# A change to a kernel

A Trainium2 kernel in raw Bass. Each change is traced through the code before it is run; then its result is given, and at the end why.

## The inputs

From the reference program:

~~~python
kernel_name = 'mk_vit_tower_postln_d2_tok_img768_r4_66b065'
~~~

The reference program's inputs, by name, type and shape:

~~~text
x: float32 [32, 3, 84, 84]
L0_tok_conv_w: float32 [192, 3, 16, 16]
L0_tok_conv_b: float32 [192]
L0_tok_pos_table: float32 [1024, 192]
L0_attn_Wq: float32 [192, 48]
L0_attn_Wkv: float32 [192, 384]
L0_attn_Wproj: float32 [192, 192]
L0_attn_bproj: float32 [192]
L0_ffn_Wg: float32 [192, 8]
L0_ffn_W1: float32 [8, 192, 768]
L0_ffn_b1: float32 [8, 768]
L0_ffn_W2: float32 [8, 768, 192]
L0_ffn_b2: float32 [8, 192]
L1_attn_Wq: float32 [192, 384]
L1_attn_Wk: float32 [192, 384]
L1_attn_Wv: float32 [192, 192]
L1_attn_lambda_p: float32 [12, 1, 1]
L1_attn_Wo: float32 [192, 192]
L1_attn_bo: float32 [192]
L1_ffn_Wg: float32 [8, 192]
L1_ffn_bg: float32 [8]
L1_ffn_Wqkv: float32 [576, 192]
L1_ffn_bqkv: float32 [576]
L1_ffn_Wproj: float32 [192, 192]
L1_ffn_bproj: float32 [192]
L1_ffn_A: float32 [8, 16, 192]
L1_ffn_ba: float32 [8, 16]
L1_ffn_Bm: float32 [8, 576, 16]
L1_ffn_bb: float32 [8, 576]
~~~

## The kernel

This version passes the check below. Parts that the changes do not touch are left out, as marked.

~~~python
from contextlib import ExitStack
import concourse.bass as bass
from concourse import mybir
F32 = mybir.dt.float32
F32R = mybir.dt.float32r
I32 = mybir.dt.int32
ALU = mybir.AluOpType
ACT = mybir.ActivationFunctionType
AX = mybir.AxisListType
B, CIN, IMG, PATCH = 32, 3, 84, 16
SIDE = 32
NB = IMG // PATCH
N = NB * NB
T = B * N
C = 192
CA, CB = 128, C - 128
KP = CIN * PATCH * PATCH
KCH = KP // 128
TT = (T + 127) // 128
TP = TT * 128
PAIRS = (TT + 1) // 2
IG = 4
G = B // IG
GT = IG * N
HALF = T // 2
EPS = 1e-5
E, HID = 8, 768
# ... lines 28 to 33 left out
WBUF, XBUF, YBUF = 4, 4, 3
TAILR = 80
WCOLS = HID + HC * C
H0, D0 = 8, 24
HG0 = H0 // 2
CH = HG0 * D0
KV = 2 * 128 + C
H1, D1 = 12, 16
HQ = 4
R = 16
ADAPT = 2.0
CONSTS = [("ident", 128), ("mask1", HQ), ("expert_rows", 128), ("iota8", E)]
MOEC = [("tri", 128), ("every", 128), ("iota128", 128), ("thr", THR), ("before", (E + 1) * E * THR), ("over", E),
        ("iota_blk", NBLK), ("ids", 2 * PICKS), ("spare_row", NBLK)]
W0A = [("wkv0", KV), ("wq0", 128), ("wp0", 2 * C), ("wg0", E)]
W0B = [("wkv0", KV), ("wq0", 128), ("bp0", C), ("wg0", E), ("b2", C)]
W1A = [("wq1", 2 * C), ("wk1", 2 * C), ("wv1", C), ("wo1", C), ("lam", H1), ("wa2", 128),
       ("wqkv", 3 * C), ("wg2", E), ("wbm", 3 * C), ("wp2", C)]
W1B = [("wq1", 2 * C), ("wk1", 2 * C), ("wv1", C), ("wo1", C), ("wg2", E), ("wa2", 128), ("wqkv", 3 * C), ("wp2", C)]
def rows(t):
    return min(128, T - 128 * t)
def view(ap, dims):
    return bass.AP(tensor=ap.tensor, offset=ap.offset, ap=[list(ap.ap[0])] + [list(d) for d in dims])
def build(nc, io):
    with ExitStack() as ctx:
        def sb(name, shape, dt=F32, scope=ctx):
            return scope.enter_context(nc.sbuf_tensor(name, shape, dt))
        def sem(name):
            return ctx.enter_context(nc.semaphore(name))
        ps = ctx.enter_context(nc.psum_tensor("ps", [128, 8, 512], F32))
        consts = sb("consts", [128, sum(w for _, w in CONSTS)])
        w0a, w0b = (sb(n, [r, sum(w for _, w in cols)]) for n, r, cols in (("w0a", 128, W0A), ("w0b", CB + 1, W0B)))
        w1a, w1b = (sb(n, [r, sum(w for _, w in cols)]) for n, r, cols in (("w1a", 128, W1A), ("w1b", 104, W1B)))
        def col(pack, cols, name, r0=0, r1=None):
            at = 0
            for n, width in cols:
                if n == name:
                    return pack[r0:r1 if r1 else pack.shape[0], at:at + width]
                at += width
# ... lines 73 to 92 stand in the diff
        wa2a, wa2b = col(w1a, W1A, "wa2"), col(w1b, W1B, "wa2", 0, CB + 1)
        wqkva, wqkvb = col(w1a, W1A, "wqkv"), col(w1b, W1B, "wqkv")
        wbm = col(w1a, W1A, "wbm")
        at_v = sum(w for _, w in W1A[:6]) + 2 * C
        wvg2a = w1a[:, at_v:at_v + C + E]
        wp2a, wp2b = col(w1a, W1A, "wp2"), col(w1b, W1B, "wp2", 0, CB + 1)
# ... lines 99 to 101 left out
        x_tok = sb("x_tok", [128, TT, C])
# ... lines 103 to 107 left out
        xa = sb("xa", [CA, TP])
        xb = sb("xb", [CB + 1, TP])
        xpa = sb("xpa", [CA, 32 * B])
        xpb = sb("xpb", [104, 32 * B])
        gate_w = sb("gate_w", [128, 8, G, E])
        gate_s = sb("gate_s", [128, 6, G])
# ... lines 114 to 121 stand in the diff
        o0 = sb("o0", [128, 2 * T], scope=early)
        s0 = sb("s0", [128, 2, 16, D0], scope=early)
        e0 = sb("e0", [128, 2, 16, D0], scope=early)
        a0T = sb("a0T", [128, 16, 128], scope=early)
        early.close()
# ... lines 127 to 140 left out
        oa = sb("oa", [CA, T], scope=late)
# ... lines 142 to 148 left out
        with ExitStack() as first:
            pat = sb("pat", [128, KCH, T + C], scope=first)
            pos_sel = sb("pos_sel", [N + 1, C + T], scope=first)
# ... lines 152 to 160 left out
        in_row = sb("in_row", [128, PICKS, 128], F32R, scope=ffn)
# ... lines 162 to 171 left out
        xs = sb("xs", [128, XBUF, C], scope=ffn)
        xga = sb("xga", [CA, 2, 128], scope=ffn)
        xgb = sb("xgb", [CB + 1, 2, 128], scope=ffn)
        hid = sb("hid", [128, 2, HID], scope=ffn)
        ys = sb("ys", [128, YBUF, C], scope=ffn)
        y2 = sb("y2", [128, TT, TOPK, C], scope=ffn)
        ffn.close()
        k_bd = sb("k_bd", [128, 3, HQ, T])
# ... lines 180 to 186 stand in the diff
        wlate_in = sem("wlate_in")
        moec_in = sem("moec_in")
        w_in = [sem(f"w_in{b}") for b in range(WBUF)]
        rows_out = sem("rows_out")
        gathered = [sem(f"gathered{b}") for b in range(XBUF)]
# ... lines 192 to 194 left out
        pool_set = sem("pool_set")
        vbd_zero = sem("vbd_zero")
        conv_done = sem("conv_done")
        x0_act, x0_dve = sem("x0_act"), sem("x0_dve")
        xT_ready = sem("xT_ready")
        xa_done, xb_done = sem("xa_done"), sem("xb_done")
        kv_ready = sem("kv_ready")
        kv_act, kv_dve = sem("kv_act"), sem("kv_dve")
        q0_ready = sem("q0_ready")
# ... lines 204 to 208 left out
        proj_ready = sem("proj_ready")
# ... lines 210 to 213 left out
        x_cast, x_split, x_twice = sem("x_cast"), sem("x_split"), sem("x_twice")
# ... lines 215 to 219 left out
        onehot_ready, ids_ready = sem("onehot_ready"), sem("ids_ready")
        from_ready, to_ready, expert_ready = sem("from_ready"), sem("to_ready"), sem("expert_ready")
        blk_gate_ready, slot_gate_ready, slot_gate_done = sem("blk_gate_ready"), sem("slot_gate_ready"), sem("slot_gate_done")
        xs_turned, xg_done = sem("xs_turned"), sem("xg_done")
# ... lines 224 to 228 left out
        v_ready, v_act, v_dve = sem("v_ready"), sem("v_act"), sem("v_dve")
# ... lines 230 to 233 left out
        ce_ready, ha_ready, ha_done, hw_done = sem("ce_ready"), sem("ha_ready"), sem("ha_done"), sem("hw_done")
# ... lines 235 to 237 left out
        def tok_bank(first, t):
            return ps[0:rows(t), first + t // 2, (t % 2) * C:(t % 2) * C + C]
        def spread(dst, src, j):
            whole = 512 // N
            cut = 512 - whole * N
            if j == 0:
                return [(view(dst[:, 0:1], [[32, whole], [1, N]]), view(src[:, 0:1], [[N, whole], [1, N]])),
                        (dst[:, 32 * whole:32 * whole + cut], src[:, whole * N:512])]
            rest = N - cut
            return [(dst[:, 32 * whole + cut:32 * whole + N], src[:, 0:rest]),
                    (view(dst[:, 32 * (whole + 1):32 * (whole + 1) + 1], [[32, B - whole - 1], [1, N]]),
                     view(src[:, rest:rest + 1], [[N, B - whole - 1], [1, N]]))]
        def dense(x):
            return x.rearrange("p (b n) -> p b n", n=N)
        def unpadded(x):
            return view(x[:, 0:1], [[32, B], [1, N]])
        QK_ORDER = [("q", 0), ("k", 0), ("q", 1), ("k", 1), ("k", 2), ("q", 2)]
        def adapted(n):
            return view(hwT[:, 512 * n:512 * n + 1], [[32, B // 2], [1, N]])
# ... lines 257 to 263 left out
        def queries_out(quad):
            par, a = quad // 2, quad % 2
            r = slice(32 * quad, 32 * quad + 32)
            return (q0[r, par, a, :, :].rearrange("p (n b) t -> p n b t", n=2),
# ... lines 268 to 274 stand in the diff
                first = (2 * h + a) * N
                for r in range(4):
                    n0 = (r - first) % 4
                    count = len(range(n0, N, 4))
                    src = ps[32 * h:32 * h + 32, O0_BANK[half], a * N + n0:a * N + n0 + 1]
                    at = 2 * HALF * half + (first + n0) // 4
                    dst = o0[32 * r:32 * r + 32, at:at + 1]
                    pairs.append((view(dst, [[16 * N, 2], [2 * N, B // 4], [1, count]]),
                                  view(src, [[512, 2], [2 * N, B // 4], [4, count]])))
# ... lines 284 to 287 left out
        def _(sp):
# ... lines 289 to 294 left out
            load(consts[:, :], io["consts"], const_in)
            load(w0a[:, :], io["w0a"], w0_in)
            load(w0b[:, :], io["w0b"], w0_in)
# ... lines 298 to 306 left out
            load(w1a[:, :], io["w1a"], wlate_in)
            load(w1b[:, :], io["w1b"], wlate_in)
            for p in range(PAIRS):
                t0, t1 = 2 * p, min(2 * p + 2, TT)
                sp.wait_ge(x_ready, t1)
                n = rows(t0)
                load(io["x_rows"][128 * t0:128 * t0 + n * (t1 - t0), :].rearrange("(t p) c -> p t c", p=n), x_tok[0:n, t0:t1, :], rows_out)
# ... lines 314 to 321 left out
            for p in range(PAIRS):
                for t in range(2 * p, min(2 * p + 2, TT)):
                    for k in range(TOPK):
                        r0 = T * k + 128 * t
                        load(y2[0:rows(t), t, k, :], io["y_rows"][r0:r0 + rows(t), :], y2_in[p])
            for t in range(TT):
                sp.wait_ge(x_ready, 3 * TT + t + 1)
                load(io["out"][128 * t:128 * t + rows(t), :], x_tok[0:rows(t), t, :], out_sent)
            sp.wait_ge(out_sent, 16 * TT)
        @block.gpsimd
        def _(pool):
            count = {}
            def fill(ap, value, s):
                pool.memset(ap, value).then_inc(s, 1)
                count[s] = count.get(s, 0) + 1
                pool.wait_ge(s, count[s])
            fill(xpa[:, :], 0.0, pool_set)
            fill(xpb[:, :], 0.0, pool_set)
            fill(xa[:, T:TP], 0.0, pool_set)
# ... lines 341 to 347 stand in the diff
            fill(xpb[CB:CB + 1, :], 1.0, pool_set)
            def rsqrt(layer):
                for pair in range(PAIRS):
                    ts = slice(2 * pair, min(2 * pair + 2, TT))
                    pool.wait_ge(veps_ready, PAIRS * layer + pair + 1)
                    pool.tensor_tensor(rstd[:, ts], veps[:, ts], neg_half[:, ts], ALU.pow).then_inc(rstd_ready, 1)
# ... lines 354 to 359 stand in the diff
            fill(ob[CB:CB + 1, :], 1.0, vbd_zero)
            fill(hwT[:, :], 0.0, vbd_zero)
            fill(lam[:, :, :, :], 1.0, vbd_zero)
            pool.wait_ge(wqk_cast, 2)
            pool.tensor_tensor(wqk_lo[:, :], wqk1a, wqk_hi[:, :].bitcast(F32), ALU.subtract).then_inc(wqk_split, 1)
            pool.wait_ge(wqk_split, 1)
            pool.tensor_tensor(wqk_tail[CB:128, :], wqk1b, wqk_tail[0:CB, :].bitcast(F32), ALU.subtract).then_inc(wqk_split, 1)
            pool.wait_ge(wqk_split, 2)
            def gather(j):
                b = j % XBUF
                if j >= XBUF:
                    pool.wait_ge(xs_turned, j - XBUF + 1)
                pool.indirect_dma_start(xs[:, b, :], None, io["x_rows"], bass.IndirectOffsetOnAxis(from_row[:, j:j + 1], 0)).then_inc(gathered[b], 16)
# ... lines 373 to 378 left out
            for j in range(XBUF):
                gather(j)
            pool.wait_ge(to_ready, 1)
            for j in range(NBLK):
                if j + XBUF < NBLK:
                    gather(j + XBUF)
                scatter(j)
            pool.wait_ge(y_ready, y_uses(NBLK - 1) + 1)
            fill(qT[:, :, T:T + 8], 0.0, vbd_zero)
            rsqrt(1)
            pool.wait_ge(xb_done, 6)
            pool.tensor_copy(dense(xt_hi[CB:128, :]), unpadded(xpb[0:CB, :])).then_inc(x_twice, 1)
# ... lines 391 to 397 stand in the diff
        @block.tensor
        def _(pe):
            def keep_busy(bank, n, width=128):
                for _ in range(n):
                    pe.matmul(ps[:, bank, 0:width], ident, w1a[:, 0:width] if width > 128 else ident, start=True, stop=True)
            def to_channels(layer, first):
                spare = {0: None, 1: [7] * 4, 2: [3, 3, 3, 0], 3: [4] * 4}[layer]
                for t in range(TT):
                    n = rows(t)
                    at = 128 * (t % 4)
                    if layer and t % 2 == 0:
                        keep_busy(spare[t // 2], 2)
                    if layer:
                        pe.wait_ge(x_ready, (layer - 1) * TT + t + 1)
# ... lines 412 to 418 stand in the diff
                return view(x[:, 32 * (B // 2) * n:32 * (B // 2) * n + 1], [[32, B // 2], [1, N]])
            for k in range(KCH):
                pe.wait_ge(patch_in[k], 16)
                for t in range(TT):
                    pe.matmul(tok_bank(0, t), pat[:, k, 128 * t:128 * t + rows(t)], pat[:, k, T:],
                              start=(k == 0 and t % 2 == 0), stop=False, skip_group_check=True)
            pe.wait_ge(const_in, 32)
            for t in range(TT):
                pe.matmul(tok_bank(0, t), sel[:, 128 * t:128 * t + rows(t)], posb,
                          start=False, stop=True, skip_group_check=True).then_inc(conv_done, 1)
            to_channels(0, 4)
            pe.wait_ge(w0_in, 32)
            pe.wait_ge(pool_set, PREP)
            for g in range(G):
                half = 1 if GT * (g + 1) <= 512 else 2
                pe.wait_ge(xa_done, half)
                pe.wait_ge(xb_done, half)
# ... lines 436 to 446 stand in the diff
                for j in range(4):
                    mm = pe.transpose(ps[:, 4 + r % 2, 128 * j:128 * j + 128],
                                      a0[:, r % 2, j // 2, 2 * (j % 2):2 * (j % 2) + 2, :, :], ident)
                mm.then_inc(a0T_ready, 1)
            def keys_by_values(r):
                wait(pe, s0_act, r)
                wait(pe, s0_dve, r)
# ... lines 454 to 461 stand in the diff
                if r == 0:
                    pe.wait_ge(q0_act, 1)
                    pe.wait_ge(q0_dve, 1)
                if r == 2:
# ... lines 466 to 472 left out
            pe.wait_ge(kv_act, 4)
            pe.wait_ge(kv_dve, 4)
            for step in range(6):
                if step < 4:
                    keys_by_values(step)
                if step >= 3:
# ... lines 479 to 488 stand in the diff
                else:
                    pe.wait_ge(o0_act, 2)
# ... lines 491 to 498 stand in the diff
                if t in (0, 4):
                    pe.wait_ge(xa_done, 3 if t == 0 else 4)
# ... lines 501 to 507 stand in the diff
                for out, tok in halves:
                    pe.matmul(out, w_hi, x_hi[:, tok], start=True, stop=False)
                    pe.matmul(out, w_hi, x_lo[:, tok], start=False, stop=False)
# ... lines 511 to 517 stand in the diff
            M = lambda t, n: gate_w[0:n, 6, t, :]
            pe.matmul(ps[:, 5, 0:E * (TT - 1)], tri, gate_w[:, 6, 0:TT - 1, :], start=True, stop=False, skip_group_check=True)
            n = rows(TT - 1)
            pe.matmul(ps[:, 5, E * (TT - 1):E * TT], tri[0:n, :], M(TT - 1, n), start=False, stop=False, skip_group_check=True)
            for t in range(TT):
                n = rows(t)
                left = TT - t
                mm = pe.matmul(ps[:, 5, E * (t + 1):E * (TT + 1)].rearrange("p (t e) -> p t e", e=E), every[0:n, :], view(M(t, n), [[0, left], [1, E]]),
                               start=False, stop=(t == TT - 1), skip_group_check=True)
            mm.then_inc(ranks_ready, 1)
            pe.wait_ge(gates_ready, 1)
            for t in range(TT):
                n = rows(t)
                mm = pe.transpose(ps[0:E, t // 4, 128 * (t % 4):128 * (t % 4) + n], gates[0:n, t, :], ident[0:n, 0:n])
            mm.then_inc(gT_ready, 1)
            pe.wait_ge(onehot_ready, 1)
            for i in range(PICKS):
                n = rows(i % TT)
# ... lines 536 to 538 left out
            for i in range(PICKS):
                n = rows(i % TT)
                mm = pe.matmul(ps[:, 7, 0:NBLK], in_row[0:n, i, :].bitcast(F32), blk_gate[0:n, i, :], start=(i == 0), stop=(i == PICKS - 1))
            mm.then_inc(slot_gate_ready, 1)
            def turn_rows(j):
                pe.wait_ge(gathered[j % XBUF], 16 * (j // XBUF + 1))
# ... lines 545 to 551 stand in the diff
                pe.wait_ge(w_in[b], 32 * (j // WBUF + 1))
                if j == 0:
                    pe.wait_ge(gT_done, 1)
                wait(pe, hid_done, j - 1)
                for k in range(HC):
                    out = ps[:, z_bank(j) + k // 4, 128 * (k % 4):128 * (k % 4) + 128]
                    pe.matmul(out, w1t[:, b, 128 * k:128 * k + 128], xga[:, j % 2, :], start=True, stop=False)
                    mm = pe.matmul(out, w1u[0:CB + 1, b, 128 * k:128 * k + 128], xgb[:, j % 2, :], start=False, stop=True)
# ... lines 560 to 572 left out
            def bias_out(p, use):
                pe.wait_ge(*Y_ENDS[use - 2])
                for t in range(2 * p, min(2 * p + 2, TT)):
                    mm = pe.matmul(ps[0:rows(t), Y_BANK[use % 2], C * (t % 2):C * (t % 2) + C], gatesT[:, 128 * t:128 * t + rows(t)], b2r,
                                   start=(t % 2 == 0), stop=True, skip_group_check=True)
# ... lines 578 to 589 left out
            def values(gs, terms, start, stop):
                for g in gs:
                    for n, (x, w) in enumerate(terms):
                        mm = pe.matmul(ps[:, 4 + g // 2, 256 * (g % 2):256 * (g % 2) + C], padded(x, g), w,
                                       start=(start and n == 0 and g % 2 == 0), stop=(stop and n == len(terms) - 1), skip_group_check=True)
                return mm
# ... lines 596 to 601 left out
            def attention(call, slots, wa, wb):
# ... lines 603 to 606 left out
                def scores(g):
                    for bank, slot, row, stack in slots:
                        for i in range(IG):
                            tok = GT * g + N * i
# ... lines 611 to 614 left out
                def turn(g):
# ... lines 616 to 619 left out
                    for b in range(3):
                        mm = pe.transpose(ps[:, 4, 128 * b:128 * b + 128], p1[:, g % 2, b, :, :], ident[:, :])
                    mm.then_inc(p1T_ready, 1)
                def times_v(g):
# ... lines 624 to 627 left out
                    for b in range(3):
                        for i in range(IG):
                            rr = 64 * (b % 2)
                            col = (128 if b == 2 else 0) + N * i
                            mm = pe.matmul(ps[rr:rr + 64, 5, col:col + N], v_bd[:, IG * g + i, b, :],
                                           p1T[:, g % 2, b, 32 * i:32 * i + N], start=True, stop=True)
                    mm.then_inc(o1_ready, 1)
                def project(t):
# ... lines 636 to 638 left out
                    cols = slice(128 * t, 128 * t + rows(t))
                    out = ps[0:rows(t), PROJ_BANKS[t // 2], (t % 2) * C:(t % 2) * C + C]
                    pe.matmul(out, oa[:, cols], wa, start=True, stop=False)
                    pe.matmul(out, ob[:, cols], wb, start=False, stop=True).then_inc(proj_ready, 1)
                for step in range(G + 3):
                    if 2 <= step < G + 2:
                        pe.wait_ge(s1_shifted, G * call + step - 1)
                    if 0 < step < G + 2:
                        keep_busy(2 * (step % 2), 2, 384)
# ... lines 648 to 657 left out
                    if last_group(t) + 4 > G + 2:
                        project(t)
            QK_JOBS = [6, 9]
            to_channels(2, 4)
            pe.wait_ge(xa_done, 6)
# ... lines 663 to 670 stand in the diff
            for n_job, (kind, stack) in enumerate(QK_ORDER):
                at = (2 * C if kind == "k" else 0) + 128 * stack
                cols = slice(at, at + 128)
                if n_job >= 2:
                    pe.wait_ge(qk_act, n_job - 1)
                    pe.wait_ge(qk_dve, n_job - 1)
                split_product(2 * (n_job % 2), wqk_hi[:, cols], wqk_lo[:, cols], wqk_tail[:, cols]).then_inc(qk_ready, 1)
# ... lines 678 to 680 left out
            pe.wait_ge(xb_done, 8)
# ... lines 682 to 684 left out
            for g in range(G):
                pe.matmul(at_group(g, 0, C + E), padded(xpa, g), wvg2a, start=(g % 2 == 0), stop=False, skip_group_check=True)
                mm = pe.matmul(at_group(g, C, C + E), padded(xpb[0:CB + 1], g), wg2b, start=False, stop=True, skip_group_check=True)
            mm.then_inc(logits_ready, 1)
            for n in range(2):
                pe.matmul(ps[:, 2 + n, 0:HALF], wa2a[:, :], half_of(xpa, n), start=True, stop=False)
                pe.matmul(ps[:, 2 + n, 0:HALF], wa2b[:, :], half_of(xpb[0:CB + 1], n), start=False, stop=True).then_inc(ha_ready, 1)
            jobs = [(0, 128), (CA, 128), (2 * CA, 128)]
            def first_term(n_job):
                c0, m = jobs[n_job]
                query_or_key(n_job, m, [(wqkva[:, c0:c0 + m], xpa)], True, False)
            def second_term(n_job):
                c0, m = jobs[n_job]
                query_or_key(n_job, m, [(wqkvb[:, c0:c0 + m], xpb)], False, False)
# ... lines 699 to 703 left out
            pe.wait_ge(ha_done, 2)
            for g in range(G):
                mm = pe.transpose(ps[0:E, 2 + g // 4, 128 * (g % 4):128 * (g % 4) + 128], gates[:, g, :], ident)
            mm.then_inc(gT_ready, 1)
# ... lines 708 to 714 stand in the diff
            pe.wait_ge(hw_done, 2)
            last_term(0)
            values(range(G), [(hwT, wvm)], False, True).then_inc(v_ready, 1)
            for n_job in range(1, 3):
# ... lines 719 to 726 left out
        def _(act):
            def copy(out, in_):
                return act.activation(out, in_, ACT.Copy)
            def channels_out(layer, first):
                for j in range(2):
                    act.wait_ge(xT_ready, layer * TT + (4 if j == 0 else TT))
                    n = 512 if j == 0 else T - 512
                    outs = spread(xpa, ps[:, first + j, :], j) if layer != 1 else []
                    if layer == 1:
                        outs.append((xa[:, 512 * j:512 * j + n], ps[:, first + j, 0:n]))
                    for out, in_ in outs:
                        ins = copy(out, in_)
                    ins.then_inc(xa_done, 1)
            act.wait_ge(conv_done, 4)
            copy(x_tok[:, 2:4, :], ps[:, 1, 0:2 * C]).then_inc(x0_act, 1)
            act.wait_ge(conv_done, 7)
            copy(x_tok[0:rows(6), 6, :], ps[0:rows(6), 3, 0:C]).then_inc(x0_act, 1)
            act.wait_ge(pool_set, PREP)
# ... lines 745 to 755 stand in the diff
            ins.then_inc(q0_act, 1)
            def a0T_out(r):
                act.wait_ge(a0T_ready, r + 1)
                copy(a0T[:, 4 * r:4 * r + 4, :], ps[:, 4 + r % 2, :]).then_inc(a0T_done, 1)
            for r in range(4):
                act.wait_ge(s0_ready, r + 1)
                for h in (2, 3):
                    ins = copy(*heads_out(h, r))
                ins.then_inc(s0_act, 1)
# ... lines 765 to 767 left out
                act.activation(e0[:, r % 2], s0[:, r % 2], ACT.Exp, scale=D0 ** -0.5).then_inc(s0_exp, 1)
            for half in range(2):
                act.wait_ge(o0_ready, half + 1)
                for out, in_ in reorder(2, half) + reorder(3, half):
                    ins = copy(out, in_)
                ins.then_inc(o0_act, 1)
# ... lines 774 to 782 left out
            copy(wqk_hi[:, :], wqk1a).then_inc(wqk_cast, 1)
            copy(wqk_tail[0:CB, :], wqk1b).then_inc(wqk_cast, 1)
            act.wait_ge(gT_ready, 1)
            copy(gatesT[:, 0:512], ps[0:E, 0, 0:512])
            copy(gatesT[:, 512:T], ps[0:E, 1, 0:T - 512]).then_inc(gT_done, 1)
            for j in range(NBLK):
# ... lines 789 to 791 left out
                z = view(ps[:, z_bank(j), 0:1], [[1, HID]])
# ... lines 793 to 797 left out
            copy(dense(x_hi[:, :]), unpadded(xpa)).then_inc(x_cast, 1)
            def attention(call, kinds, exps):
                def values_out():
                    act.wait_ge(v_ready, call + 1)
# ... lines 802 to 807 left out
                for n_job, (kind, stack, m) in enumerate(kinds):
# ... lines 809 to 814 left out
                    if kind == "q":
                        copy(qT[0:m, stack, HALF:T], src).then_inc(qk_act, 1)
                    else:
                        for h in range(HQ):
                            mm = act.activation(k_bd[0:m, stack, h, HALF:T], src, ACT.Copy, scale=head_mask1[0:m, h:h + 1])
                        mm.then_inc(qk_act, 1)
                def p1T_out(g):
# ... lines 822 to 824 left out
                    copy(p1T[:, g % 2, :, :], ps[:, 4, 0:384]).then_inc(p1T_done, 1)
                def o_out(g):
                    act.wait_ge(o1_ready, G * call + g + 1)
                    copy(oa[:, GT * g:GT * g + GT], ps[:, 5, 0:GT])
                    copy(ob[0:CB, GT * g:GT * g + GT], ps[0:CB, 5, 128:128 + GT]).then_inc(o1_done, 1)
# ... lines 830 to 840 left out
            for n in range(2):
                act.wait_ge(ha_ready, n + 1)
                copy(adapted(n), ps[:, 2 + n, 0:HALF].rearrange("p (b n) -> p b n", n=N)).then_inc(ha_done, 1)
            act.wait_ge(gT_ready, 2)
            copy(xpb[96:104, 0:512], ps[0:E, 2, :]).then_inc(gT_done, 1)
            attention(1, [("q", 0, 128), ("k", 0, 128), ("kq", 1, 64)], 12)
        @block.vector
        def _(dve):
            links = [0]
            def link(ins):
                links[0] += 1
                ins.then_inc(dve_chain, 1)
# ... lines 853 to 856 left out
            dve.tensor_copy(x_tok[:, 0:2, :], ps[:, 0, 0:2 * C]).then_inc(x0_dve, 1)
            dve.wait_ge(conv_done, 6)
            dve.tensor_copy(x_tok[:, 4:6, :], ps[:, 2, 0:2 * C]).then_inc(x0_dve, 1)
            def channels_out(layer, first):
# ... lines 861 to 867 stand in the diff
            dve.wait_ge(pool_set, PREP)
# ... lines 869 to 879 stand in the diff
            ins.then_inc(q0_dve, 1)
            def shift0(r):
                dve.wait_ge(s0_ready, r + 1)
                for h in (0, 1):
                    ins = dve.tensor_copy(*heads_out(h, r))
                ins.then_inc(s0_dve, 1)
# ... lines 886 to 888 left out
                dve.tensor_tensor(s0[:, r % 2], s0[:, r % 2], over(st0[:, 0, :], D0), ALU.subtract).then_inc(s0_shifted, 1)
            def norm0(r):
# ... lines 891 to 894 left out
                for gg in range(2):
                    part = e0[:, r % 2].rearrange("p (g a i) e -> p g i a e", i=IG, g=2)[:, gg]
                    inv = st0[:, 2, :].rearrange("p (g a i) -> p g i a", i=IG, g=2)[:, gg]
                    ins = dve.tensor_tensor(a0[:, r % 2, gg, :, :, 0:D0], part, over(inv, D0), ALU.mult)
                ins.then_inc(a0_ready, 1)
# ... lines 900 to 904 left out
            def split_w1(e):
                dve.wait_ge(w1_cast, 2 * (e + 1))
                j = e % 2
                dve.tensor_tensor(w1_lo[:, j, :], w1_raw[:, 0, :], w1_hi[:, j, :].bitcast(F32), ALU.subtract).then_inc(w1_split, 1)
                low = w1_tail[CB:128, j, :]
                dve.tensor_tensor(low, w1_raw[CB:128, 1, :], low.bitcast(F32), ALU.subtract).then_inc(w1_split, 1)
            def split_w2(e):
                dve.wait_ge(w2_cast, 2 * (e + 1))
                j = e % 2
                dve.tensor_tensor(w2_lo[:, j], w2_raw[:, :, 0:CA], w2_hi[:, j].bitcast(F32), ALU.subtract).then_inc(w2_split, 1)
                dve.tensor_tensor(w2_tail[:, j, :, CB:2 * CB], w2_raw[:, :, CA:C], w2_tail[:, j, :, 0:CB].bitcast(F32), ALU.subtract).then_inc(w2_split, 1)
            for half in range(2):
                dve.wait_ge(o0_ready, half + 1)
                for out, in_ in reorder(0, half) + reorder(1, half):
                    ins = dve.tensor_copy(out, in_)
                ins.then_inc(o0_dve, 1)
            def stats_of(layer, pair, first, res):
                t0, t1 = 2 * pair, min(2 * pair + 2, TT)
                n = rows(t0)
# ... lines 924 to 928 left out
                else:
                    dve.wait_ge(proj_ready, (layer - (layer > 1)) * TT + t1)
                    dve.tensor_tensor(h_tok[0:n, t0:t1, :], ps[0:n, first, 0:(t1 - t0) * C].rearrange("p (t c) -> p t c", c=C),
                                      res[0:n, t0:t1, :], ALU.add).then_inc(summed, 1)
                dve.wait_ge(summed, PAIRS * layer + pair + 1)
                for t in range(t0, t1):
                    ins = dve.bn_stats(stats[0:n, t, :], h_tok[0:n, t, :])
                link(ins)
                for t in range(t0, t1):
                    ins = dve.bn_aggr(mv[0:n, t, :], stats[0:n, t, :])
                link(ins)
                dve.tensor_scalar(veps[:, t0:t1], mv[:, t0:t1, 1], EPS, None, ALU.add).then_inc(veps_ready, 1)
            def normalized(layer, pair):
                dve.wait_ge(rstd_ready, PAIRS * layer + pair + 1)
                for t in range(2 * pair, min(2 * pair + 2, TT)):
                    n = rows(t)
                    dve.tensor_scalar(x_tok[0:n, t, :], h_tok[0:n, t, :], mv[0:n, t, 0:1], rstd[0:n, t:t + 1],
                                      ALU.subtract, ALU.mult).then_inc(x_ready, 1)
# ... lines 947 to 949 left out
                    if pair >= 1:
                        normalized(layer, pair - 1)
                normalized(layer, PAIRS - 1)
            layernorm(0, [2, 3, 4, 5], x_tok)
# ... lines 954 to 960 stand in the diff
                S = lambda k: gate_s[:, k, 0:tiles]
                grid = view(iota8[:, 0:1], [[0, tiles], [1, E]])
                dve.wait_ge(logits_ready, n + 1)
                dve.tensor_copy(W(0), src).then_inc(logits_read, 1)
                dve.wait_ge(logits_read, n + 1)
                link(dve.tensor_reduce(S(0), W(0), AX.X, ALU.max))
                dve.tensor_tensor(W(1), W(0), over(S(0), E), ALU.subtract).then_inc(shift_ready, 1)
# ... lines 968 to 990 left out
            link(dve.tensor_tensor(over_cmp[:, :].rearrange("p (e m) -> p e m", m=THR), over(totals, THR), view(thresholds, [[0, E], [1, THR]]), ALU.is_gt))
            link(dve.tensor_tensor(over_part[:, :, :], view(over_cmp[:, :], [[0, E + 1], [1, E * THR]]), before.rearrange("p (i n) -> p i n", i=E + 1), ALU.mult))
            link(dve.tensor_reduce(over_at[:, :], over_part[:, :, :], AX.X, ALU.add))
            link(dve.scalar_tensor_tensor(over_to[:, :], over_at[:, 0:E], 128.0, over_base, ALU.mult, ALU.add))
            link(dve.scalar_tensor_tensor(places[:, 0], rank, 128.0, view(over_to[:, :], [[0, TT], [1, E]]), ALU.is_ge, ALU.mult))
            link(dve.tensor_tensor(places[:, 1], rank, places[:, 0], ALU.add))
            link(dve.tensor_tensor(picked[:, :, :, :], hot, view(places[:, 1, 0, 0:1], [[0, TOPK], [1, TT * E]]).rearrange("p k (t e) -> p k t e", e=E), ALU.mult))
# ... lines 998 to 1003 left out
            link(dve.tensor_tensor(in_blk[:, :, :], over(slots[:, 2, :], NBLK), view(iota_blk, [[0, PICKS], [1, NBLK]]), ALU.is_equal))
            dve.tensor_tensor(blk_ids[:, :, :, :], over(in_blk[:, :, :], 2), view(ids, [[2, PICKS], [0, NBLK], [1, 2]]), ALU.mult)
            dve.tensor_tensor(in_row[:, :, :], over(slots[:, 1, :], 128), view(iota128, [[0, PICKS], [1, 128]]), ALU.is_equal).then_inc(onehot_ready, 1)
            link(dve.tensor_tensor(picked[:, :, :, :], hot, view(gates[:, 0, 0:1], [[0, TOPK], [1, TT * E]]).rearrange("p k (t e) -> p k t e", e=E), ALU.mult))
# ... lines 1008 to 1014 left out
            link(dve.tensor_tensor(blk_cmp[:, :, :], view(over_at[:, 1:E + 1], [[0, NDYN], [1, E]]), over(iota_blk[:, E:NBLK], E), ALU.is_le))
# ... lines 1016 to 1018 left out
            dve.tensor_copy(slot_gate[:, :], ps[:, 7, 0:NBLK]).then_inc(slot_gate_done, 1)
            dve.wait_ge(slot_gate_done, 1)
            dve.wait_ge(vbd_zero, 1)
            def turned(j):
                dve.wait_ge(xs_turned, j + 1)
# ... lines 1024 to 1030 stand in the diff
                if j + 2 < NBLK:
                    turned(j + 2)
                use = y_uses(j)
                dve.wait_ge(y_ready, use + 1)
                if j >= YBUF:
                    dve.wait_ge(scattered[j % YBUF], 16 * (j // YBUF))
                dve.tensor_scalar(ys[:, j % YBUF, :], ps[:, Y_BANK[use % 2], 0:C], slot_gate[:, j:j + 1], None, ALU.mult).then_inc(ys_done, 1)
                if j in B2_AFTER:
                    p = B2_AFTER[j]
                    t0, t1 = 2 * p, min(2 * p + 2, TT)
                    n = rows(t0)
                    dve.wait_ge(y_ready, use + 2)
                    dve.tensor_tensor(x_tok[0:n, t0:t1, :], ps[0:n, Y_BANK[(use + 1) % 2], 0:(t1 - t0) * C].rearrange("p (t c) -> p t c", c=C),
                                      x_tok[0:n, t0:t1, :], ALU.add).then_inc(b2_done, 1)
            layernorm(1, [0, 1, 2, 3], x_tok)
# ... lines 1046 to 1056 stand in the diff
                def values_out():
                    dve.wait_ge(v_ready, call + 1)
                    for i in (0, 1):
                        for h in range(HQ):
                            src = view(ps[32 * i:32 * i + 32, 4, 16 * h:16 * h + 1], [[256, G], [64, 3], [1, 16]])
                            dst = view(v_bd[32 * h:32 * h + 32, i, 0, 16 * h:16 * h + 1], [[IG * C, G], [64, 3], [1, 16]])
                            ins = dve.tensor_copy(dst, src)
                    ins.then_inc(v_dve, 1)
                for n_job, (kind, stack, m) in enumerate(kinds):
# ... lines 1066 to 1068 left out
                    src = ps[0:m, 2 * (n_job % 2), 0:HALF]
                    if kind == "kq":
                        dve.tensor_copy(qT[0:m, stack, 0:HALF], ps[m:2 * m, 2 * (n_job % 2), 0:HALF])
                    if kind == "q":
                        dve.tensor_copy(qT[0:m, stack, 0:HALF], src).then_inc(qk_dve, 1)
                    else:
                        dve.tensor_tensor(k_bd[0:m, stack, :, 0:HALF], view(src, [[0, HQ], [1, HALF]]),
                                          over(head_mask1[0:m, :], HALF), ALU.mult).then_inc(qk_dve, 1)
                def shift(g):
                    n = G * call + g
                    dve.wait_ge(s1_ready, n + 1)
                    first = 2 * (g % 2)
                    if two_sets:
                        parts = [(0, 24, view(ps[:, first, 0:1], [[512, 2], [N, 12], [1, N]]))]
                    else:
                        parts = [(0, 8, view(ps[:, first, 0:1], [[N, 8], [1, N]])), (8, 12, view(ps[:, first + 1, 0:1], [[N, 4], [1, N]]))]
                    for a, b, src in parts:
# ... lines 1086 to 1093 left out
                        ins = dve.tensor_tensor(s, src, over(top2, N), ALU.subtract)
                    ins.then_inc(s1_shifted, 1)
# ... lines 1096 to 1127 left out
            dve.tensor_copy(xpb[96:104, 512:1024], ps[0:E, 3, :]).then_inc(gT_dve, 1)
            for n in range(2):
                dve.wait_ge(ha_done, n + 1)
                dve.wait_ge(ce_ready, n + 1)
                dve.tensor_tensor(adapted(n), adapted(n), ps[:, 2 + n, 0:HALF].rearrange("p (b n) -> p b n", n=N), ALU.mult).then_inc(hw_done, 1)
            attention(1, [("q", 0, 128), ("k", 0, 128), ("kq", 1, 64)], False)
            layernorm(3, PROJ_BANKS, x_tok)
def kernel(**inputs):
# ... lines 1136 to 1141 left out
    tok = np.arange(T)
    row = np.arange(128)
    at = np.arange(NB) * SIDE // NB
# ... lines 1145 to 1158 left out
    wq0 = np.zeros((C, 2, 2, 32), np.float32)
# ... lines 1160 to 1162 left out
    wp0 = np.zeros((4, 32, 2, C), np.float32)
# ... lines 1164 to 1180 left out
    consts = {
# ... lines 1182 to 1221 left out
~~~

## The check

Each version is built for the chip and then run in the instruction-level simulator with its race detector on. The run must end, and the outputs must be finite and agree with the reference within bounds. A version can fail by a data race, a semaphore race, a deadlock, NaN or inf, wrong values, a read of memory that it has not written, or a refusal by the build. The simulator fills memory that was never written with NaN and refuses most reads of bytes that still belong to an earlier tile. The race detector takes semaphore waits and drains, with what follows from them, as order. Queue order serves between TensorE's matmuls and transposes, except in the row-tile case below; on another engine it does not order a compute instruction's write after an earlier compute instruction's read, whatever the distance. It also counts as data races, when nothing orders them, two engines on one PSUM bank and 32-partition quadrant, reads included; two matmuls from different row tiles of one tiling mode into one bank and quadrant; and two Pool instructions in which different Q7 cores both read or both write the same 16 partitions, the cores being counted from each operand's start partition. A wait on an engine's compute instruction covers its earlier compute instructions. Most reads of SBUF or PSUM bytes last written under another tensor's name are refused, padding included.

## Change 1, to the kernel above

~~~diff
--- before.py
+++ after.py
@@ -73,20 +73,20 @@
             raise KeyError(name)
         ident = col(consts, CONSTS, "ident")
         head_mask1 = col(consts, CONSTS, "mask1")
-        expert_rows = col(consts, CONSTS, "expert_rows", 96, 104)
+        expert_rows = col(consts, CONSTS, "expert_rows", 0, 104)
         iota8 = col(consts, CONSTS, "iota8")
         moec = sb("moec", [128, sum(w for _, w in MOEC)])
         tri, every, iota128 = (col(moec, MOEC, n) for n in ("tri", "every", "iota128"))
         thresholds, before, over_base = (col(moec, MOEC, n) for n in ("thr", "before", "over"))
         iota_blk, ids, spare_row = (col(moec, MOEC, n) for n in ("iota_blk", "ids", "spare_row"))
-        wkv0a, wkv0b = col(w0a, W0A, "wkv0"), col(w0b, W0B, "wkv0", 0, CB)
-        wq0a, wq0b = col(w0a, W0A, "wq0"), col(w0b, W0B, "wq0", 0, CB)
+        wkv0a, wkv0b = col(w0a, W0A, "wkv0"), col(w0b, W0B, "wkv0")
+        wq0a, wq0b = col(w0a, W0A, "wq0"), col(w0b, W0B, "wq0")
         wp0 = col(w0a, W0A, "wp0").rearrange("p (s c) -> p s c", s=2)
         bp0 = col(w0b, W0B, "bp0", CB, CB + 1)
-        wg0a, wg0b = col(w0a, W0A, "wg0"), col(w0b, W0B, "wg0", 0, CB)
+        wg0a, wg0b = col(w0a, W0A, "wg0"), col(w0b, W0B, "wg0")
         b2r = col(w0b, W0B, "b2", 0, E)
         wqk1a, wqk1b = w1a[:, 0:4 * C], w1b[0:CB, 0:4 * C]
-        wv1a, wv1b = col(w1a, W1A, "wv1"), col(w1b, W1B, "wv1", 0, CB)
+        wv1a, wv1b = col(w1a, W1A, "wv1"), col(w1b, W1B, "wv1", 0, CB + 1)
         wo1a, wo1b = col(w1a, W1A, "wo1"), col(w1b, W1B, "wo1", 0, CB + 1)
         lam_raw = col(w1a, W1A, "lam")
         wg2b = col(w1b, W1B, "wg2", 0, CB + 1)
@@ -114,8 +114,7 @@
         gates = sb("gates", [128, G, E])
         gatesT = sb("gatesT", [E, T])
         early = ExitStack()
-        k0 = sb("k0", [128, G, 256], scope=early)
-        v0 = sb("v0", [128, G, IG, C], scope=early)
+        kv0 = sb("kv0", [128, G, KV], scope=early)
         q0 = sb("q0", [128, 2, 2, B // 2, N], scope=early)
         st0 = sb("st0", [128, 3, 16], scope=early)
         a0 = sb("a0", [128, 2, 2, IG, 2, 32], scope=early)
@@ -180,7 +179,7 @@
         x_hi = sb("x_hi", [CA, T], F32R)
         x_lo = sb("x_lo", [CA, T], F32R)
         xt_hi = sb("xt_hi", [128, T], F32R)
-        xt_lo = sb("xt_lo", [CB, T], F32R)
+        xt_lo = sb("xt_lo", [CB + 1, T], F32R)
         patch_in = [sem(f"patch_in{k}") for k in range(KCH)]
         const_in = sem("const_in")
         w0_in = sem("w0_in")
@@ -268,7 +267,7 @@
                     view(ps[r, 4, N * par:N * par + 1], [[512, 2], [2 * N, B // 4], [1, N]]))
         def heads_out(h, r):
             return (s0[32 * h:32 * h + 32, r % 2].rearrange("p (j i) e -> p j i e", i=IG),
-                    view(ps[32 * h:32 * h + 32, 0, D0 * h:D0 * h + 1], [[512, 4], [CH, IG], [1, D0]]))
+                    view(ps[32 * h:32 * h + 32, 0, D0 * h:D0 * h + 1], [[CH, 4], [512, IG], [1, D0]]))
         def reorder(h, half):
             pairs = []
             for a in range(2):
@@ -341,7 +340,6 @@
             fill(xb[0:CB, T:TP], 0.0, pool_set)
             fill(a0[:, :, :, :, :, D0:32], 0.0, pool_set)
             fill(q0[:, :, :, :, :], 0.0, pool_set)
-            fill(v0[:, :, :, :], 0.0, pool_set)
             fill(mv[:, :, :], 1.0, pool_set)
             fill(neg_half[:, :], -0.5, pool_set)
             fill(xb[CB:CB + 1, :], 1.0, pool_set)
@@ -354,6 +352,7 @@
                     pool.wait_ge(rstd_ready, PAIRS * layer + pair + 1)
             rsqrt(0)
             fill(xgb[CB:CB + 1, :, :], 1.0, vbd_zero)
+            fill(xt_lo[CB:CB + 1, :].bitcast(F32), 0.0, vbd_zero)
             pool.wait_ge(proj_ready, TT)
             fill(v_bd[:, :, :, :], 0.0, vbd_zero)
             fill(p1[:, :, :, :, N:32], 0.0, vbd_zero)
@@ -391,7 +390,7 @@
             pool.wait_ge(x_twice, 1)
             rsqrt(2)
             rsqrt(3)
-        PREP = 11
+        PREP = 10
         PROJ_BANKS = [6, 7, 6, 7]
         def last_group(t):
             return (128 * t + rows(t) - 1) // GT
@@ -412,7 +411,7 @@
                     else:
                         pe.wait_ge([x0_dve, x0_act][(t // 2) % 2], t // 4 + 1)
                     pe.transpose(ps[:, first + t // 4, at:at + n], x_tok[0:n, t, 0:CA], ident[0:n, 0:n])
-                    pe.transpose(ps[0:CB, first + 2 + t // 4, at:at + n], x_tok[0:n, t, CA:C], ident[0:n, 0:n]).then_inc(xT_ready, 1)
+                    pe.transpose(ps[:, first + 2 + t // 4, at:at + n], x_tok[0:n, t, CB:C], ident[0:n, 0:n]).then_inc(xT_ready, 1)
             def padded(x, g):
                 return x[:, 128 * g:128 * g + 128]
             def half_of(x, n):
@@ -436,11 +435,11 @@
                 if g >= 4:
                     pe.wait_ge([kv_act, kv_dve][g % 2], (g - 4) // 2 + 1)
                 pe.matmul(ps[:, g % 4, 0:KV], padded(xpa, g), wkv0a[:, :], start=True, stop=False)
-                pe.matmul(ps[:, g % 4, 0:KV], padded(xpb[0:CB], g), wkv0b[:, :], start=False, stop=True).then_inc(kv_ready, 1)
+                pe.matmul(ps[:, g % 4, 0:KV], padded(xpb[0:CB + 1], g), wkv0b[:, :], start=False, stop=True).then_inc(kv_ready, 1)
             for n in range(2):
                 out = ps[:, 4 + n, 0:HALF]
                 pe.matmul(out, wq0a, half_of(xpa, n), start=True, stop=False)
-                pe.matmul(out, wq0b, half_of(xpb[0:CB], n), start=False, stop=True).then_inc(q0_ready, 1)
+                pe.matmul(out, wq0b, half_of(xpb[0:CB + 1], n), start=False, stop=True).then_inc(q0_ready, 1)
             def turn_a0(r):
                 pe.wait_ge(a0_ready, r + 1)
                 wait(pe, a0T_done, r - 1)
@@ -454,8 +453,11 @@
                 for gg in range(2):
                     g = 2 * r + gg
                     for a in range(2):
-                        mm = pe.matmul(ps[:, 2 * gg + a, 0:IG * CH], k0[:, g, 128 * a:128 * a + 128],
-                                       v0[:, g, :, CH * a:CH * a + CH], start=True, stop=True)
+                        at = CH * (2 * gg + a)
+                        for i in range(IG):
+                            image = slice(32 * i, 32 * i + N)
+                            mm = pe.matmul(ps[:, i, at:at + CH], kv0[image, g, 128 * a:128 * a + 128],
+                                           kv0[image, g, 256 + CH * a:256 + CH * a + CH], start=True, stop=True)
                 mm.then_inc(s0_ready, 1)
             def by_queries(r):
                 pe.wait_ge(a0T_done, r + 1)
@@ -479,10 +481,15 @@
                     by_queries(step - 3)
                 if 2 <= step:
                     turn_a0(step - 2)
-            keep_busy(2, 6)
+            def project_bias(ts):
+                for t in ts:
+                    pe.matmul(tok_bank(2, t), xb[CB:CB + 1, 0:rows(t)], bp0, start=(t % 2 == 0), stop=False, skip_group_check=True)
+            project_bias(range(0, 4))
             by_queries(3)
-            keep_busy(2, 6)
+            project_bias(range(4, TT))
             for t in range(TT):
+                if t == HALF // 128:
+                    keep_busy(6, 6)
                 if 128 * t + rows(t) <= HALF:
                     pe.wait_ge(o0_act, 1)
                     pe.wait_ge(o0_dve, 1)
@@ -491,8 +498,8 @@
                     pe.wait_ge(o0_dve, 2)
                 n = rows(t)
                 for s in range(2):
-                    pe.matmul(tok_bank(2, t), view(o0[:, 256 * t + s:256 * t + s + 1], [[2, n]]), wp0[:, s, :], start=(s == 0), stop=False)
-                pe.matmul(tok_bank(2, t), xb[CB:CB + 1, 0:n], bp0, start=False, stop=True).then_inc(proj_ready, 1)
+                    mm = pe.matmul(tok_bank(2, t), view(o0[:, 256 * t + s:256 * t + s + 1], [[2, n]]), wp0[:, s, :], start=False, stop=(s == 1), skip_group_check=True)
+                mm.then_inc(proj_ready, 1)
             to_channels(1, 0)
             pe.wait_ge(summed, 4)
             for t in range(TT):
@@ -501,7 +508,7 @@
                     pe.wait_ge(xb_done, 3 if t == 0 else 4)
                 cols = slice(128 * t, 128 * t + 128)
                 pe.matmul(ps[:, 4, E * t:E * t + E], xa[:, cols], wg0a, start=True, stop=False)
-                mm = pe.matmul(ps[:, 4, E * t:E * t + E], xb[0:CB, cols], wg0b, start=False, stop=True)
+                mm = pe.matmul(ps[:, 4, E * t:E * t + E], xb[:, cols], wg0b, start=False, stop=True)
             mm.then_inc(logits_ready, 1)
             def split_product(banks, w_hi, w_lo, w_tail):
                 halves = [(ps[:, banks + n, 0:HALF], slice(n * HALF, (n + 1) * HALF)) for n in range(2)]
@@ -511,7 +518,7 @@
                     pe.matmul(out, w_lo, x_hi[:, tok], start=False, stop=False)
                     pe.matmul(out, w_tail, xt_hi[:, tok], start=False, stop=False)
                 for out, tok in halves:
-                    mm = pe.matmul(out, w_tail[0:CB], xt_lo[:, tok], start=False, stop=True)
+                    mm = pe.matmul(out, w_tail[0:CB + 1], xt_lo[:, tok], start=False, stop=True)
                 return mm
             pe.wait_ge(moec_in, 16)
             pe.wait_ge(picks_ready, 1)
@@ -545,7 +552,7 @@
                 wait(pe, xg_done, 2 * (j - 1))
                 bank = XT_BANK[j % 2]
                 pe.transpose(ps[:, bank, 0:128], xs[:, j % XBUF, 0:CA], ident)
-                pe.transpose(ps[0:CB, bank, 128:256], xs[:, j % XBUF, CA:C], ident).then_inc(xs_turned, 1)
+                pe.transpose(ps[:, bank, 128:256], xs[:, j % XBUF, CB:C], ident).then_inc(xs_turned, 1)
             def block_in(j):
                 b = j % WBUF
                 pe.wait_ge(xg_done, 2 * (j + 1))
@@ -663,8 +670,8 @@
             pe.wait_ge(xb_done, 6)
             pe.wait_ge(summed, 8)
             pe.wait_ge(wlate_in, 32)
-            pe.wait_ge(vbd_zero, 7)
-            values(range(G), [(xpa, wv1a), (xpb[0:CB], wv1b)], True, True).then_inc(v_ready, 1)
+            pe.wait_ge(vbd_zero, 8)
+            values(range(G), [(xpa, wv1a), (xpb[0:CB + 1], wv1b)], True, True).then_inc(v_ready, 1)
             pe.wait_ge(wqk_split, 2)
             pe.wait_ge(x_split, 2)
             pe.wait_ge(x_twice, 1)
@@ -708,7 +715,7 @@
             pe.wait_ge(gT_done, 2)
             pe.wait_ge(gT_dve, 1)
             for n in range(2):
-                pe.matmul(ps[:, 2 + n, 0:HALF], expert_rows, half_of(xpb[96:104], n), start=True, stop=True).then_inc(ce_ready, 1)
+                pe.matmul(ps[:, 2 + n, 0:HALF], expert_rows, half_of(xpb, n), start=True, stop=True).then_inc(ce_ready, 1)
             wvb, wvm = wqkvb[:, 2 * C:], wbm[:, 2 * C:]
             second_term(0)
             values(range(G), [(xpb, wvb)], False, False)
@@ -745,11 +752,7 @@
             channels_out(0, 4)
             for g in range(0, G, 2):
                 act.wait_ge(kv_ready, g + 1)
-                copy(k0[:, g, :], ps[:, g % 4, 0:256])
-                for i in range(IG):
-                    quad = slice(32 * i, 32 * i + 32)
-                    ins = copy(v0[quad, g, i, :], ps[quad, g % 4, 256:KV])
-                ins.then_inc(kv_act, 1)
+                copy(kv0[:, g, :], ps[:, g % 4, 0:KV]).then_inc(kv_act, 1)
             act.wait_ge(q0_ready, 2)
             for quad in (0, 2):
                 ins = copy(*queries_out(quad))
@@ -861,7 +864,7 @@
                 for j in range(2):
                     dve.wait_ge(xT_ready, layer * TT + (4 if j == 0 else TT))
                     n = 512 if j == 0 else T - 512
-                    outs = spread(xpb[0:CB], ps[0:CB, first + 2 + j, :], j)
+                    outs = spread(xpb[0:CB], ps[CB:128, first + 2 + j, :], j)
                     for out, in_ in outs:
                         ins = dve.tensor_copy(out, in_)
                     ins.then_inc(xb_done, 1)
@@ -869,11 +872,7 @@
             channels_out(0, 4)
             for g in range(1, G, 2):
                 dve.wait_ge(kv_ready, g + 1)
-                dve.tensor_copy(k0[:, g, :], ps[:, g % 4, 0:256])
-                for i in range(IG):
-                    quad = slice(32 * i, 32 * i + 32)
-                    ins = dve.tensor_copy(v0[quad, g, i, :], ps[quad, g % 4, 256:KV])
-                ins.then_inc(kv_dve, 1)
+                dve.tensor_copy(kv0[:, g, :], ps[:, g % 4, 0:KV]).then_inc(kv_dve, 1)
             dve.wait_ge(q0_ready, 2)
             for quad in (1, 3):
                 ins = dve.tensor_copy(*queries_out(quad))
@@ -954,7 +953,7 @@
             halves = [slice(0, 512), slice(512, T)]
             for j, cols in enumerate(halves):
                 dve.wait_ge(xT_ready, TT + (4 if j == 0 else TT))
-                dve.tensor_copy(xb[0:CB, cols], ps[0:CB, 2 + j, 0:cols.stop - cols.start]).then_inc(xb_done, 1)
+                dve.tensor_copy(xb[0:CB, cols], ps[CB:128, 2 + j, 0:cols.stop - cols.start]).then_inc(xb_done, 1)
             def gating(n, factor, src):
                 tiles = src.ap[-2][1] if len(src.ap) == 3 else src.ap[1][1] * src.ap[2][1]
                 W = lambda k: gate_w[:, k, 0:tiles, :]
@@ -1024,7 +1023,7 @@
                 wait(dve, z_ready, j - 1)
                 bank = XT_BANK[j % 2]
                 dve.tensor_copy(xga[:, j % 2, :], ps[:, bank, 0:128]).then_inc(xg_done, 1)
-                dve.tensor_copy(xgb[0:CB, j % 2, :], ps[0:CB, bank, 128:256]).then_inc(xg_done, 1)
+                dve.tensor_copy(xgb[0:CB, j % 2, :], ps[CB:128, bank, 128:256]).then_inc(xg_done, 1)
             turned(0)
             turned(1)
             for j in range(NBLK):
@@ -1046,11 +1045,11 @@
             channels_out(2, 4)
             dve.wait_ge(xb_done, 6)
             link(dve.tensor_copy(dense(xt_hi[0:CB, :]), unpadded(xpb[0:CB, :])))
-            dve.tensor_tensor(dense(xt_lo[:, :]), unpadded(xpb[0:CB, :]), dense(xt_hi[0:CB, :].bitcast(F32)), ALU.subtract).then_inc(x_split, 1)
+            dve.tensor_tensor(dense(xt_lo[0:CB, :]), unpadded(xpb[0:CB, :]), dense(xt_hi[0:CB, :].bitcast(F32)), ALU.subtract).then_inc(x_split, 1)
             dve.wait_ge(x_cast, 1)
             dve.tensor_tensor(dense(x_lo[:, :]), unpadded(xpa), dense(x_hi[:, :].bitcast(F32)), ALU.subtract).then_inc(x_split, 1)
             dve.wait_ge(lam_ready, 1)
-            dve.wait_ge(vbd_zero, 7)
+            dve.wait_ge(vbd_zero, 8)
             for bank, slot, h in ((0, 1, 0), (1, 1, 4), (1, 2, 8)):
                 link(dve.tensor_scalar(lam[:, bank, slot, :], lam_exp[:, h:h + HQ], -1.0, None, ALU.mult))
             def attention(call, kinds, two_sets):
~~~

### Trace

1. The hunks in order.
- Views: `expert_rows` becomes rows 0:104; `wkv0b`, `wq0b`, `wg0b`, `wv1b` become 65 rows.
- `k0` and `v0` become `kv0 [128, G, 448]`. `xt_lo` grows from 64 to 65 partitions, same bytes per partition.
- `heads_out` swaps its strides. The `v0` fill goes, and PREP goes from 11 to 10. A Pool fill of `xt_lo[64:65]` is added after the `xgb` fill.
- `to_channels` and `turn_rows` transpose `CB:C` into all 128 partitions.
- kv, q0, gating, `wv1` and the last `split_product` term use K = 65.
- `keys_by_values` becomes 16 matmuls of K = 25 in banks 0..3.
- The projection bias moves ahead into banks 2..5; `keep_busy` moves to bank 6.
- `vbd_zero` waits go from 7 to 8. The expert matmul uses K = 104. kv evacuations become one copy. DVE readers take `ps[CB:128]`.

2. Counts. `pool_set` fills now: xpa, xpb, xa, xb, a0, q0, mv, neg_half, the xb ones row, the xpb ones row: 10, matching PREP. `vbd_zero` fills: xgb, xt_lo, v_bd, p1, ob, hwT, lam, qT: 8, matching both waits. `dve.wait_ge(vbd_zero, 1)` still names the xgb fill, the first on that semaphore. Counts agree.

3. `keys_by_values`. CH = 4·24 = 96. For r = 0, gg = 0, a = 0, `at` = 0; at the last, gg = a = 1, `at` = 288, ending at 384, inside one bank. Image i is at partitions 32i..32i+24 and writes bank i. Do different row tiles meet in a bank? No: row tile i always goes to bank i, through every r. Moving columns end at 256+96+96 = 448 = KV. `heads_out` reads j by `[CH, 4]` and i by `[512, IG]`, the mirror of the new layout. Each product is a single start-and-stop matmul, so a later `start` clears only bits, not finished data (the Trainium skill's page on PSUM). Each matmul now reads only its own image's rows, so `v0`'s zeroing is not missed. The wait on `kv_act`/`kv_dve` 4 covers all eight groups.

4. Bias first. `project_bias(range(0, 4))` writes banks 2 and 3, which held s0 of r = 3. Have ACT and DVE read them? `turn_a0(3)` at step 5 waits `a0_ready` 4, which follows norm0(3), itself downstream of the score copies; the exact waits inside the score chain are left out, though e0 comes from the whole of s0. Row tile 64 entering bank 3 after row tile 96 is then ordered by a semaphore. Banks 4 and 5 for t = 4..6 come after `by_queries(3)`, which waits `a0T_done` 4, so ACT has read both. Flags: t even starts, t odd finds clear bits and overwrites, and the main matmuls add with `start=False`. That is one `start` per bank, as required.

5. `keep_busy(6, 6)` runs at t = 3, after `o0_act`/`o0_dve` 1 only. O0_BANK is left out. `by_queries(0)` runs while banks 0..3 hold s0 and 4..5 serve a0T, so half 0 must occupy 6 and 7, whose copies are waited on. Half 1 is not shown; nothing printed puts it in bank 6.

6. Turned channels. The transpose of `CB:C` puts channels 128..191 at partitions 64..127, and DVE reads `ps[CB:128]`. The first transpose of each pair already used every quadrant in its own bank. In layer 1, bank 2 is rewritten at t = 0 after `x_ready` 1, past the projection read. The expert rows: `xpb` rows 65..95 are zero from the fill, rows 0..63 are covered by `xb_done` 8, rows 96..103 by `gT_done` and `gT_dve`.

7. Weight rows. Row 64 of wkv0, wq0, wg0, wv1 and rows 0..64 of `expert_rows` must be zero, or a proper bias. The host packing is left out, so this is not settled; `w0b` and `w1b` are loaded whole, so the bytes are written.

8. `xt_lo` row 64. The new line is `fill(xt_lo[CB:CB + 1, :].bitcast(F32), 0.0, vbd_zero)`, right after `rsqrt(0)`. Who owns those bytes then? `xt_lo` is allocated after `ffn.close()`, with k_bd, x_hi, x_lo, xt_hi before it. From the freed base: k_bd takes 3·4·800·4 = 38400 B, the next three 3200 B each, so `xt_lo` covers 48000..51200.

9. How far does ffn reach from that base? Printed: in_row 7168, xs 3072, xga 1024, xgb 1024, hid 6144, ys 2304, y2 10752: 31488 B. The weight buffers, whose declarations are left out but which `block_in` reads as `w1t[:, b, ...]` and `w1u[0:CB + 1, b, ...]` over WBUF = 4, add 12288 B each, and the second weights of HC·C columns add more. With HC = 6 that is about 18432, for a total above 74000 B. So `xt_lo` falls inside the ffn span if the freed space is reused, which is the purpose of closing ffn. The exact tensor is not printed. in_row opens the printed ffn list and xs to y2 close it, so the offset near 48000 points to the hidden middle: weight slots, including partition 64.

10. Ordering. The fill runs after the first layernorm statistics, before the expert phase. The other writers in the expert phase are the weight DMAs (signalled on `w_in`) or DVE's routing tables. DVE waits only `vbd_zero` 1, the xgb fill, before `turned`, and its routing writes come earlier still. No printed wait by SP on `vbd_zero` exists; the first wait by another engine on `vbd_zero` for more than 1 is PE's and DVE's `vbd_zero` 8, long after. So the memset and the ffn write to partition 64 are unordered. The contrast is `fill(qT[:, :, T:T + 8], ...)`, which Pool issues after `y_ready`.

11. If the ffn writer were ordered (xs, hid, y2), the same bytes would still be overwritten by ffn data. Then `pe.matmul(out, w_tail[0:CB + 1], xt_lo[:, tok], ...)` would read row 64 as last written under another name, which is refused. DVE's later write covers only `xt_lo[0:CB]` and does not restore row 64.

12. Weighing. Counts, banks and the new score layout hold. The fault is the early zeroing of row 64 in memory still to be used by the expert phase. The unordered write against weight loads or routing tables is met first; a refused read at the split product is the second form. Hidden layout leaves some room for a pass. The forecast is a data race.

Verdict before the run: it fails with a data race (chance of passing: 17 in 100).

### Result

The version failed with a data race.

~~~text
RaceCondition: Single-core race (core 0)
WRITE(in_row) without proper synchronization with prior op WRITE(xt_lo) which is Pool instruction #21, but this WRITE is only synchronized with Pool instructions through #19.
Prior Instruction I-402 :  PL Memset wait:S[vbd_zero]>=1 out=[dt.float32@xt_lo_set+51200:[[800, 1], [1, 800]]] mode=Const constant=0  update:S[vbd_zero]++1
Current Instruction I-3055 : DVE TensorTensor out=[dt.float32r@in_row_set:[[1792, 128], [1, 1792]]] in=[dt.int32@slots_set+14:[[42, 128], [1, 14], [0, 128]], dt.float32@moec_set+256:[[898, 128], [0, 14], [1, 128]]] op=AluOpType.is_equal  update:S[onehot_ready]++1
~~~

## Trying a fix

Step 10 found this fault. Pool #21 is the `xt_lo` memset; DVE's `in_row` write is ordered through Pool #19 only. Row 64 must be zeroed after all expert accesses. Pool's `xb_done` 6 wait follows layernorm 1; `y_ready` alone does not cover the last scatter's read.

~~~diff
--- before.py
+++ after.py
@@ -353,5 +353,4 @@
             rsqrt(0)
             fill(xgb[CB:CB + 1, :, :], 1.0, vbd_zero)
-            fill(xt_lo[CB:CB + 1, :].bitcast(F32), 0.0, vbd_zero)
             pool.wait_ge(proj_ready, TT)
             fill(v_bd[:, :, :, :], 0.0, vbd_zero)
@@ -387,4 +386,5 @@
             rsqrt(1)
             pool.wait_ge(xb_done, 6)
+            fill(xt_lo[CB:CB + 1, :].bitcast(F32), 0.0, vbd_zero)
             pool.tensor_copy(dense(xt_hi[CB:128, :]), unpadded(xpb[0:CB, :])).then_inc(x_twice, 1)
             pool.wait_ge(x_twice, 1)
~~~

The fill now follows the expert phase, and `vbd_zero` still ends at 8. `channels_out(2)` and `to_channels(2, 4)` signal `xb_done` 6 without needing `vbd_zero` 8, so no cycle forms. PE waits for 8 before reading row 64, and DVE's `xt_lo[0:CB]` write is disjoint from it. The remaining risk is nonzero host data in the widened weight rows, or a left-out wait; a pass is likelier. Chance of passing: 80 in 100.

The patched version passed the check.

The patched version passed; it was not run on a chip. It cures the fault with no new wait, and gives up only the fill's early place. Beside the `qT` fill would likely do for `in_row`. "must be zeroed after all expert accesses" is too strong: only accesses to row 64's bytes count. "signal `xb_done` 6" is wrong of `to_channels(2, 4)`: it raises `xT_ready`, on which `channels_out(2)` waits.

## Why change 1 failed

By the check's text, semaphore waits and drains, with what follows from them, order two engines' writes to the same bytes. Before the change no such order was needed here: `xt_lo` had 64 rows, the last product read `w_tail[0:CB]`, and the printed writer of `xt_lo` was DVE, after layernorm 1. After the change Pool zeroes row 64 in bytes that DVE later writes as `in_row`, and no wait orders the two. DVE's wait for 1 on `vbd_zero` would not help: it stands after the `in_row` write, is met by the `xgb` fill alone and says nothing of the fill after it.

A chip would be harmed (not run): the Trainium skill's overview page calls unsynchronized access a real hazard, and even if the zeros land first, `in_row` overwrites bytes of row 64 that `w_tail[0:CB + 1]` later multiplies.

The trace in hindsight. The forecast was right. Steps 8 and 10 decided it: the owner of the bytes of the early fill, and the absence of a printed wait by another engine for the second `vbd_zero` increment before 8. Step 9 is false in "points to the hidden middle: weight slots"; the message names `in_row`. Its placing rested on left-out declarations, and tensors ahead of `in_row` were not allowed for. Its printed sum, 31488 B, holds. Step 8 is slightly off in "right after `rsqrt(0)`": the `xgb` fill stands between, as step 1 says. Step 10 kept DVE's routing tables as the other candidate, which is the true pair. Step 11's second form follows from the same early fill and is gone in the patched version. The pass settles the doubts of steps 5 and 7, O0_BANK and the host packing, for the simulator.

To carry over. When a change adds an early write to a tensor allocated after a scope has closed, check which earlier tensors own those bytes and whether the write waits until their last use is over. A wait for an earlier fill on the same semaphore does not cover it.
